# A change to a kernel

A Trainium2 kernel in raw Bass. Each change is traced through the code before it is run; then its result is given, and at the end why.

## The inputs

From the reference program:

~~~python
kernel_name = 'mk_gps_d1_gnn_r8_b8ba03'
~~~

The reference program's inputs, by name, type and shape:

~~~text
x: float32 [6250, 256]
src: int32 [206250]
dst: int32 [206250]
L0_gnn_W: float32 [2, 4, 512, 256]
L0_gnn_envW: float32 [2, 256, 4]
L0_gnn_envb: float32 [2, 4]
L0_mix_w_qkv: float32 [1536, 256]
L0_mix_w_out: float32 [256, 512]
L0_mix_b_out: float32 [256]
L0_ffn_attention_mask: float32 [8, 1, 1, 512]
L0_ffn_wr: float32 [256, 1]
L0_ffn_br: float32 [1]
L0_ffn_w1: float32 [256, 1024]
L0_ffn_b1: float32 [1024]
L0_ffn_w2: float32 [1024, 256]
L0_ffn_b2: float32 [256]
~~~

## The kernel

This version passes the check below. Parts that the changes do not touch are left out, as marked.

~~~python
import concourse.bass as bass
from concourse import mybir
from contextlib import ExitStack
import numpy as np
P = 128
N = 6250
D = 256
E = 206250
TG = 7
NT = TG * TG
NP = NT * P
GR = TG * P
HR = GR // 2
EXPERTS = 4
H = 1024
KV = 1024
HEAD = 64
EPS = 1e-5
F = 2048
BITS, ROW_BITS = 18, 11
EP = 125
EC = E // EP
CB = 13
NODE = (1 << CB) - 1
KEY_BASE = 0x40000000
KEY_PAD = 0x44000000
SPARE = 7168
A_ROWS = SPARE + (1 << (BITS - CB))
TURN = F // P
TURNS = E // F
LAST = -(-(E - TURNS * F) // P)
TOPK = N // 2 - 1
CH = 5
CHUNKS = CH * CH
SLOTS = CHUNKS * P
LIST_SPARE = 4096
FH = CH * P // 2
def before(j, ring):
    if j >= ring:
        return j - ring + 1
    return max(i for i in range(TG) if i % ring == j % ring) - TG + 1
def ge(eng, sem, value, nop=False):
    if not (isinstance(value, int) and value <= 0):
        eng.wait_ge(sem, value)
        if nop and not isinstance(value, int):
            eng.nop(nofuse=True)
def build(nc, x, src, dst, gw, envw, envb, wkv, wq, wo, bo, wr, br, w1, b1, w2, b2, out):
    f32, i32, f16 = mybir.dt.float32, mybir.dt.int32, mybir.dt.float16
    ALU = mybir.AluOpType
    ACT = mybir.ActivationFunctionType
    AX = mybir.AxisListType.X
    ctx = ExitStack()
    with ctx:
        def sb(name, shape, dt):
            return ctx.enter_context(nc.sbuf_tensor(name, shape, dt))
        def sem(name):
            return ctx.enter_context(nc.semaphore(name))
        def sems(name, n):
            return [sem(f"{name}{i}") for i in range(n)]
        def dram(name, shape, dt):
            return nc.dram_tensor(name, shape, dt).ap()
        class Carver:
            def __init__(self, base):
                self.base, self.at = base, 0
            def __call__(self, n, dt=f32):
                a = self.base[:, self.at:self.at + n]
                self.at += n
                assert self.at <= self.base.shape[1]
                return a if dt == f32 else a.bitcast(dt)
        ZW = NT * D
# ... lines 71 to 86 left out
        ones_f = sb("ones_f", [P, P], f32)
        tri = sb("tri", [P, P], f32)
# ... lines 89 to 100 left out
        wcol = sb("wcol", [P, NT], f32)
        bound = sb("bound", [P, 2 * TG], i32)
        ps = ctx.enter_context(nc.psum_tensor("ps", [P, 8, 512], f32))
# ... lines 104 to 134 left out
        xn2 = c(TG * D).rearrange("p (j d) -> p j d", j=TG)
        base = c(TG * D).rearrange("p (j d) -> p j d", j=TG)
        wr_sb, junk = c(D), c(D)
        br_sb = c(1)
# ... lines 139 to 144 left out
        xg = c(CH * D).rearrange("p (j d) -> p j d", j=CH)
        bg = c(CH * D).rearrange("p (j d) -> p j d", j=CH)
        yo = c(CH * D).rearrange("p (j d) -> p j d", j=CH)
        yt = c(2 * D).rearrange("p (j d) -> p j d", j=2)
        fj, fw = c(D), c(CH)
        u_t, cand, t1, take = c(1, i32), c(1, i32), c(1, i32), c(1, i32)
        hits, part = c(NT), c(1)
        gt, eq, cum, tot, scan, sel = c(NT), c(NT), c(NT), c(NT), c(NT), c(NT)
        ntot = c(1)
        nid, slot_i, skip_i = c(NT, i32), c(NT, i32), c(NT, i32)
        pad_ids = c(SLOTS - TOPK, i32)
        idx = c(CHUNKS, i32)
        cur_g, cur_s = c(CH, i32), c(CH, i32)
        A = dram("A", [A_ROWS << CB, 1], f16)
        A_tiles = A[0:NP << CB, :].rearrange("(ct p r) o -> p ct (r o)", p=P, r=NODE + 1)
        zero_rows = zs1[:].rearrange("p t s d -> p (t s d)")[:, 0:NP]
# ... lines 161 to 163 left out
        invd = dram("invd", [1, NP], f32)
        xn2d = dram("xn2d", [NP + P, D], f32)
        d_last, d_carry = dram("d_last", [P, 1], f32), dram("d_carry", [P, 1], f32)
        chosen = dram("chosen", [LIST_SPARE + NP, 1], i32)
        def rows(t):
            return t.rearrange("(n p) d -> p n d", p=P)
        consts = sem("consts")
# ... lines 171 to 174 left out
        zero_made, a_zeroed = sem("zero_made"), sem("a_zeroed")
# ... lines 176 to 189 left out
        w_done, acc_init, acc_done = sem("w_done"), sem("acc_init"), sem("acc_done")
        zn_ready, hi2_done, lo2_done, zn_st = sem("zn_ready"), sem("hi2_done"), sem("lo2_done"), sems("zn_st", 4)
        inv_st, inv_ld, xp_ld = sem("inv_st"), sem("inv_ld"), sems("xp_ld", TG)
        x1_done, var2_ready, std2_ready, end_ready = sem("x1_done"), sem("var2_ready"), sem("std2_ready"), sem("end_ready")
        end_st = sems("end_st", TG)
        wcol_ready, wcol_cut, cand_ready, counted, cnt_read = sem("wcol_ready"), sem("wcol_cut"), sem("cand_ready"), sem("counted"), sem("cnt_read")
        slots_ready, list_st, list_in, pads_st = sem("slots_ready"), sem("list_st"), sem("list_in"), sem("pads_st")
        idx_cp = sem("idx_cp")
        g_in, f_t, f_tc, h_done, h_act, y_done, y_read, yo_ready, y_st = (
            sems("g_in", CH), sem("f_t"), sem("f_tc"), sem("h_done"), sem("h_act"), sem("y_done"), sem("y_read"), sem("yo_ready"), sems("y_st", CH))
        fw_ready = sem("fw_ready")
        NSTEP = [0]
        T_ORDER = [(4, 5), (6,), (0, 1), (2, 3)]
        TB = len(T_ORDER)
        def bank(b, n=1):
            return ps[:, b:b + n, :].rearrange("p b c -> p (b c)")
        ps_sort = bank(0, 4)
# ... lines 207 to 215 left out
        def groups(eng, body, last_apart=False):
            body(0)
            with eng.Fori(1, TG - 1 if last_apart else TG) as g:
                body(g)
            if last_apart:
                body(TG - 1)
        @block.sync
        def _(sp):
# ... lines 224 to 244 left out
            def loads(g):
                for j in range(TG):
                    ge(sp, xn_done, g * TG - TG + j + 1, nop=True)
                    sp.dma_start(x_in[:, j, :], rows(x)[:, g * TG + j, :]).then_inc(x_ld[j], 16)
            def stores(g):
                for j in range(TG):
                    ge(sp, xn_done, g * TG + j + 1, nop=True)
                    sp.dma_start(rows(zd[0])[:, g * TG + j, :], xn[:, j, :]).then_inc(xn_st[j], 16)
                    ge(sp, xT_copied, g * TG + j + 1, nop=True)
                    sp.dma_start(xTd[:, g * TG + j, :], xnT[:, j, :]).then_inc(xT_st[j], 16)
# ... lines 255 to 264 left out
            def mix_loads(g):
                for j in range(TG):
                    ge(sp, xp_ready, g * TG - TG + j + 1, nop=True)
                    if isinstance(g, int) and g == 0:
                        sp.wait_ge(kv_done, NT)
                    sp.dma_start(x_in[:, j, :], rows(x)[:, g * TG + j, :]).then_inc(x_ld[j], 16)
                    sp.dma_start(xnT[:, j, :], xTd[:, g * TG + j, :]).then_inc(x_ld[j], 16)
            def mix_stores(g):
                for j in range(TG):
                    ge(sp, xp_ready, g * TG + j + 1, nop=True)
                    sp.dma_start(rows(xpd)[:, g * TG + j, :], xn[:, j, :]).then_inc(xp_st[j], 16)
# ... lines 276 to 294 left out
                def ends(g):
                    for j in range(TG):
                        ge(sp, end_ready, g * TG + j + 1, nop=True)
                        sp.dma_start(rows(xn2d[0:NP, :])[:, g * TG + j, :], xn2[:, j, :]).then_inc(end_st[j], 16)
                        sp.dma_start(rows(out[0:NP, :])[:, g * TG + j, :], base[:, j, :]).then_inc(end_st[j], 16)
                def z_loads(g, js):
                    for j in js:
                        ge(sp, acc_init, NT * l + g * TG - TG + j + 1, nop=True)
                        sp.dma_start(z_in[:, j, :], rows(zd[l])[:, g * TG + j, :]).then_inc(z_ld[j], 16)
# ... lines 304 to 335 left out
            sp.wait_ge(a_used, 4 * TG * TG)
            sp.wait_ge(w_done, 2 * NT)
            sp.dma_start(w2_sb, w2).then_inc(ffn_in, 16)
            sp.dma_start(b1_sb, b1).then_inc(ffn_in, 16)
            sp.dma_start(b2_sb, b2).then_inc(ffn_in, 16)
            sp.wait_ge(slots_ready, 2)
            sp.dma_start(chosen[TOPK:SLOTS, :].rearrange("s o -> o s"), pad_ids[0:1, :]).then_inc(pads_st, 16)
            sp.dma_start(xn2d[NP:NP + P, :], xn2[:, 0, :]).then_inc(pads_st, 16)
            sp.dma_start(out[NP:NP + P, :], xn2[:, 0, :]).then_inc(pads_st, 16)
            sp.wait_ge(pads_st, 48)
            sp.wait_ge(list_st, 16 * NT)
            sp.dma_start(idx, chosen[0:SLOTS, :].rearrange("(p c) o -> p (c o)", p=P)).then_inc(list_in, 16)
        @block.gpsimd
        def _(pool):
            nc.gpsimd.memset(ones_f[:], 1.0).then_inc(order_in, 1)
            pool.wait_ge(order_in, 1)
            nc.gpsimd.affine_select(out=ident[:], in_=ones_f[:], compare_op=ALU.is_equal, fill=0.0, base=0,
                                    pattern=[[-1, P]], channel_multiplier=1).then_inc(consts, 1)
            nc.gpsimd.iota(qid, pattern=[[0, 1]], base=0, channel_multiplier=1).then_inc(consts, 1)
            nc.gpsimd.iota(pos, pattern=[[1, F]], base=0, channel_multiplier=F,
                           allow_small_or_imprecise_dtypes=True).then_inc(consts, 1)
            nc.gpsimd.iota(same, pattern=[[1, F]], base=0, channel_multiplier=F).then_inc(consts, 1)
            nc.gpsimd.affine_select(out=tri[:], in_=ones_f[:], compare_op=ALU.is_ge, fill=0.0, base=0,
                                    pattern=[[1, P]], channel_multiplier=-1).then_inc(consts, 1)
            pool.wait_ge(a_zeroed, 16 * NT)
            pool.wait_ge(lists_ready, 2)
            by_turn = addr[:].rearrange("p (m q) -> p q m", q=P)
            by_turn_cnt = cnt16[:].rearrange("p (m q) -> p q m", q=P)
            cp = [0]
            def turn(i, s, n=TURN, sem_=None, q=None):
                q = 2 * i + s if q is None else q
                nc.gpsimd.tensor_copy(cur_addr[:, s, 0:n], by_turn[:, q, 0:n]).then_inc(idx_cp, 1)
                nc.gpsimd.tensor_copy(cur_cnt[:, s, 0:n], by_turn_cnt[:, q, 0:n]).then_inc(idx_cp, 1)
                ge(pool, idx_cp, 2 * q + 2, nop=True)
                for m in range(n):
                    nc.gpsimd.indirect_dma_start(A, bass.IndirectOffsetOnAxis(ap=cur_addr[:, s, m:m + 1], axis=0),
                                                 cur_cnt[:, s, m:m + 1], None).then_inc(scat[s] if sem_ is None else sem_, 16)
            def pair(i):
                for s in (0, 1):
                    if not (isinstance(i, int) and i == 0):
                        ge(pool, scat[s], 16 * TURN * i, nop=True)
                        pool.sem_inc(landed, 1)
                    turn(i, s)
            pair(0)
            with pool.Fori(1, TURNS // 2) as i:
                pair(i)
            pool.wait_ge(scat[0], 16 * TURN * (TURNS // 2))
            pool.sem_inc(landed, 1)
            turn(0, 0, LAST, scat[2], TURNS)
            pool.wait_ge(scat[1], 16 * TURN * (TURNS // 2))
            pool.sem_inc(landed, 1)
            pool.wait_ge(scat[2], 16 * LAST)
            pool.sem_inc(landed, 1)
            pool.wait_ge(wcol_ready, 1)
            nc.gpsimd.affine_select(out=wcol[:, NT - 1:NT], in_=wcol[:, NT - 1:NT], compare_op=ALU.is_ge,
                                    fill=-3.0e38, base=N - 1 - (NT - 1) * P, pattern=[[0, 1]],
                                    channel_multiplier=-1).then_inc(wcol_cut, 1)
            nc.gpsimd.iota(nid, pattern=[[P, NT]], base=0, channel_multiplier=1).then_inc(wcol_cut, 1)
            nc.gpsimd.iota(skip_i, pattern=[[P, NT]], base=LIST_SPARE, channel_multiplier=1).then_inc(wcol_cut, 1)
            nc.gpsimd.iota(pad_ids, pattern=[[1, SLOTS - TOPK]], base=NP, channel_multiplier=0).then_inc(wcol_cut, 1)
            pool.wait_ge(slots_ready, 1)
            for t in range(NT):
                nc.gpsimd.indirect_dma_start(chosen, bass.IndirectOffsetOnAxis(ap=slot_i[:, t:t + 1], axis=0),
                                             nid[:, t:t + 1], None).then_inc(list_st, 16)
            pool.wait_ge(list_in, 16)
            for j in range(TG):
                pool.wait_ge(end_st[j], 32 * TG)
            CP0 = 2 * TURNS + 2
            def gathers(g):
                ge(pool, h_done, 16 * g, nop=True)
                ge(pool, yo_ready, CH * g, nop=True)
                nc.gpsimd.tensor_copy(cur_g, idx[:, bass.ds(g * CH, CH)]).then_inc(idx_cp, 1)
                ge(pool, idx_cp, CP0 + 2 * g + 1, nop=True)
                for j in range(CH):
                    nc.gpsimd.indirect_dma_start(xg[:, j, :], None, xn2d,
                                                 bass.IndirectOffsetOnAxis(ap=cur_g[:, j:j + 1], axis=0)).then_inc(g_in[j], 16)
                    nc.gpsimd.indirect_dma_start(bg[:, j, :], None, out,
                                                 bass.IndirectOffsetOnAxis(ap=cur_g[:, j:j + 1], axis=0)).then_inc(g_in[j], 16)
            def scatters(g):
                if not (isinstance(g, int) and g == 0):
                    for j in range(CH):
                        ge(pool, y_st[j], 16 * g, nop=True)
                nc.gpsimd.tensor_copy(cur_s, idx[:, bass.ds(g * CH, CH)]).then_inc(idx_cp, 1)
                ge(pool, idx_cp, CP0 + 2 * g + 2, nop=True)
                for j in range(CH):
                    ge(pool, yo_ready, CH * g + j + 1, nop=True)
                    nc.gpsimd.indirect_dma_start(out, bass.IndirectOffsetOnAxis(ap=cur_s[:, j:j + 1], axis=0),
                                                 yo[:, j, :], None).then_inc(y_st[j], 16)
            gathers(0)
            scatters(0)
            with pool.Fori(1, CH) as g:
                gathers(g)
                scatters(g)
            for j in range(CH):
                pool.wait_ge(y_st[j], 16 * CH)
        @block.scalar
        def _(act):
            act.wait_ge(zero_made, 1)
            with act.Fori(0, NT) as t:
                act.dma_start(A_tiles[:, t, 0:NP], zero_rows).then_inc(a_zeroed, 16)
            a = sum(range(1, ROW_BITS + 1)) % 2
            c = 0
            for k in range(ROW_BITS + 1, BITS + 1):
                for stages in (k - ROW_BITS, ROW_BITS):
                    c += 1
                    act.wait_ge(tposed, 2 * c - 1)
                    nc.scalar.copy(keys[1 - a][:, 0:F // 2], ps_sort[:, 0:F // 2]).then_inc(half_copied, 1)
                    a = (a + 1 + stages) % 2
            act.wait_ge(a_zeroed, 16 * NT)
            def deviations(g):
                act.wait_ge(var_ready, g + 1)
                nc.scalar.activation(std[:], mv[:, :, 1], ACT.Sqrt, bias=eps[:]).then_inc(std_ready, 1)
            def first(g, more=True):
                for s in range(TG + 2):
                    if s == 5 and more:
# ... lines 451 to 483 left out
            for l in range(2):
                def layer(g):
                    G = g + TG * l
# ... lines 487 to 517 left out
                        act.wait_ge(var2_ready, g + 1)
                        nc.scalar.activation(std[:], mv[:, :, 1], ACT.Sqrt, bias=eps[:]).then_inc(std2_ready, 1)
                groups(act, layer)
            def ffn(g):
                for j in range(CH):
                    act.wait_ge(f_t, CH * g + j + 1)
                    nc.scalar.copy(x2T[:, :, j * P:(j + 1) * P],
                                   ps_T[:, j % 2, :].rearrange("p (k r) -> p k r", k=2)).then_inc(f_tc, 1)
                for half in range(2):
                    for m in range(8):
                        q = half * 8 + m
                        act.wait_ge(h_done, 16 * g + q + 1)
                        if q == 0:
                            ge(act, y_done, CH * g)
                        nc.scalar.activation(hT[:, m, half * FH:(half + 1) * FH], bank(q % 2)[:, 0:FH],
                                             ACT.Gelu_apprx_tanh, bias=b1_sb[:, m:m + 1]).then_inc(h_act, 1)
            act.wait_ge(ffn_in, 96)
            ffn(0)
            with act.Fori(1, CH) as g:
                ffn(g)
        @block.vector
        def _(dve):
            base_n, k_n = [0], [0]
            def link(ins):
                k_n[0] += 1
                ins.then_inc(step, 1)
                dve.wait_ge(step, base_n[0] + k_n[0])
            def linked(body, count=TG, last_apart=False):
                start = base_n[0] + k_n[0]
                base_n[0], k_n[0] = start, 0
                body(0)
                per = k_n[0]
                looped = count - 1 if last_apart else count
                with dve.Fori(1, looped) as g:
                    base_n[0], k_n[0] = start + g * per, 0
                    body(g)
                    assert k_n[0] == per
                base_n[0], k_n[0] = start + looped * per, 0
                if last_apart:
                    body(count - 1, False)
            I = lambda ap: ap.bitcast(i32)
# ... lines 559 to 586 left out
            for k in range(1, BITS + 1):
# ... lines 588 to 600 left out
                K = keys[a[0]]
# ... lines 602 to 614 left out
            K = keys[0]
# ... lines 616 to 718 left out
            def mix(g):
                for j in range(TG):
                    n = g * TG + j
                    dve.wait_ge(mix_done, n + 1)
                    ge(dve, xp_st[j], 16 * g)
                    link(nc.vector.tensor_tensor(xn[:, j, :], bank(j % 4)[:, 0:D], x_in[:, j, :], ALU.add))
                    nc.vector.tensor_tensor(xn[:, j, :], xn[:, j, :], bo_sb, ALU.add).then_inc(xp_ready, 1)
            dve.wait_ge(lo_done, NT)
            linked(mix)
            for l in range(2):
                def layer(g):
                    G = g + TG * l
# ... lines 731 to 785 left out
                    if l == 1:
# ... lines 787 to 794 left out
                        for j in range(TG):
                            ge(dve, end_st[j], 32 * g)
                            link(nc.vector.tensor_scalar(xn2[:, j, :], x1[:, j, :], mv[:, j, 0:1], rstd[:, j:j + 1],
                                                         ALU.subtract, ALU.mult))
                            nc.vector.tensor_tensor(base[:, j, :], x1[:, j, :], xn2[:, j, :], ALU.add).then_inc(end_ready, 1)
                            link(nc.vector.tensor_tensor_reduce(junk, xn2[:, j, :], wr_sb, 1.0, 0.0, ALU.mult, ALU.add,
                                                                red[:, 3, j:j + 1]))
                        link(nc.vector.tensor_scalar(wcol[:, bass.ds(g * TG, TG)], red[:, 3, :], br_sb, None, ALU.add))
                linked(layer)
            nc.vector.sem_inc(wcol_ready, 1)
            dve.wait_ge(wcol_cut, 4)
            for j in range(TG):
                dve.wait_ge(end_st[j], 32 * TG)
            link(nc.vector.memset(xn2[:, 0, :], 0.0))
            link(nc.vector.memset(u_t, 0))
            asked = [0]
            def as_float(u, target):
                link(nc.vector.tensor_scalar(t1, u, 31, 0x7FFFFFFF, ALU.arith_shift_right, ALU.bitwise_and))
                link(nc.vector.tensor_tensor(target, t1, u, ALU.bitwise_xor))
                link(nc.vector.tensor_scalar(target, target, -1, None, ALU.bitwise_xor))
            def count(target, op):
                link(nc.vector.tensor_scalar(hits, wcol[:], target.bitcast(f32), None, op, ALU.add, accum_out=part))
                nc.vector.sem_inc(cand_ready, 1)
                asked[0] += 1
                dve.wait_ge(counted, asked[0])
            for b in range(31, -1, -1):
                bit = (1 << b) if b < 31 else -(1 << 31)
                link(nc.vector.tensor_scalar(cand, u_t, bit, None, ALU.bitwise_or))
                as_float(cand, take)
                count(take, ALU.is_ge)
                link(nc.vector.tensor_scalar(t1, bank(5)[:, 0:1], TOPK - 0.5, float(bit), ALU.is_ge, ALU.mult))
                link(nc.vector.tensor_tensor(u_t, u_t, t1, ALU.bitwise_or))
            as_float(u_t, take)
            thr = take.bitcast(f32)
            count(take, ALU.is_gt)
            link(nc.vector.tensor_copy(ntot, bank(5)[:, 0:1]))
            link(nc.vector.tensor_scalar(ntot, ntot, -1.0, float(TOPK), ALU.mult, ALU.add))
            link(nc.vector.tensor_scalar(gt, wcol[:], thr, None, ALU.is_gt))
            link(nc.vector.tensor_scalar(eq, wcol[:], thr, None, ALU.is_equal))
            def ranks(flags, into):
                nc.vector.sem_inc(cand_ready, 1)
                asked[0] += 1
                dve.wait_ge(counted, asked[0])
                link(nc.vector.tensor_copy(tot, bank(6)[:, 64:64 + NT]))
                link(nc.vector.tensor_tensor_scan(scan, tot, tot, 0.0, ALU.add, ALU.bypass))
                link(nc.vector.tensor_tensor(scan, scan, tot, ALU.subtract))
                link(nc.vector.tensor_tensor(into, bank(6)[:, 0:NT], scan, ALU.add))
            ranks(eq, cum)
            link(nc.vector.tensor_scalar(cum, cum, ntot, None, ALU.is_le))
            link(nc.vector.tensor_tensor(eq, eq, cum, ALU.mult))
            link(nc.vector.tensor_tensor(sel, eq, gt, ALU.add))
            ranks(sel, cum)
            link(nc.vector.tensor_scalar(slot_i, cum, -1.0, None, ALU.add))
            link(nc.vector.tensor_scalar(hits, sel, -1.0, 1.0, ALU.mult, ALU.add))
            link(nc.vector.tensor_copy(I(tot), hits))
            link(nc.vector.copy_predicated(slot_i, I(tot), skip_i))
            nc.vector.sem_inc(slots_ready, 2)
            def ffn(g):
                ge(dve, yo_ready, CH * g)
                for j in range(CH):
                    dve.wait_ge(g_in[j], 32 * (g + 1))
                    link(nc.vector.tensor_tensor_reduce(fj, xg[:, j, :], wr_sb, 1.0, 0.0, ALU.mult, ALU.add, fw[:, j:j + 1]))
                link(nc.vector.tensor_scalar(fw, fw, br_sb, None, ALU.add))
                for j in range(CH):
                    dve.wait_ge(y_done, CH * g + j + 1)
                    ge(dve, y_st[j], 16 * g)
                    ge(dve, yo_ready, CH * g + (j - 1 if j >= 2 else 0))
                    nc.vector.tensor_tensor(yt[:, j % 2, :], bank(2 + j % 2)[:, 0:D], b2_sb, ALU.add).then_inc(y_read, 1)
                    dve.wait_ge(y_read, CH * g + j + 1)
                    nc.vector.scalar_tensor_tensor(yo[:, j, :], yt[:, j % 2, :], fw[:, j:j + 1], bg[:, j, :],
                                                   ALU.mult, ALU.add).then_inc(yo_ready, 1)
            dve.wait_ge(ffn_in, 96)
            start = base_n[0] + k_n[0]
            base_n[0], k_n[0] = start, 0
            ffn(0)
            per = k_n[0]
            with dve.Fori(1, CH) as g:
                base_n[0], k_n[0] = start + g * per, 0
                ffn(g)
        @block.tensor
        def _(pe):
            pe.wait_ge(consts, 1)
            a = sum(range(1, ROW_BITS + 1)) % 2
            c = 0
            def turn_over(K):
                pe.wait_ge(order_out, c)
                for m in range(F // P):
                    last = nc.tensor.transpose(ps_sort[:, m * P:(m + 1) * P], K[:, m * P:(m + 1) * P], ident[:])
                    if m % (F // P // 2) == F // P // 2 - 1:
                        last.then_inc(tposed, 1)
            for k in range(ROW_BITS + 1, BITS + 1):
                for stages in (k - ROW_BITS, ROW_BITS):
# ... lines 887 to 946 left out
            for l in range(2):
# ... lines 948 to 951 left out
                def aggregate(g, b, between=None):
                    G = g + TG * l
# ... lines 954 to 969 left out
                def layer(g):
                    G = g + TG * l
# ... lines 972 to 986 left out
                    def experts(j):
                        ge(pe, acc_done, G * TG + before(j, 2))
                        if j == 1:
                            pe.wait_ge(lg_read, G + 1)
                        for b in range(2):
                            q = slice(b * 512, (b + 1) * 512)
                            for i, kc in enumerate((2, 3, 0, 1)):
                                if b == 0 and i == 2:
                                    pe.wait_ge(agg_evac, 4 * G + (2 if j < 3 else 4))
                                w = zT[:, j, (kc - 2) * P:(kc - 1) * P] if kc >= 2 else aggT[:, kc, j * P:(j + 1) * P]
                                last = nc.tensor.matmul(ps_out[j % 2][:, q], w, gw_sb[:, kc, q], start=(i == 0), stop=(i == 3))
                        last.then_inc(w_done, 1)
                    aggregate(g, 0, logits)
                    if isinstance(g, int) and g == 0:
# ... lines 1001 to 1004 left out
                    for j in range(3, TG):
                        experts(j)
                groups(pe, layer)
            def summed(n):
                pe.wait_ge(cand_ready, n)
            for n in range(33):
                summed(n + 1)
                nc.tensor.matmul(bank(5)[:, 0:1], ones_f[:], part, start=True, stop=True).then_inc(counted, 1)
            for n, flags in ((33, eq), (34, sel)):
                summed(n + 1)
                nc.tensor.matmul(bank(6)[:, 0:NT], tri[:], flags, start=True, stop=True)
                nc.tensor.matmul(bank(6)[:, 64:64 + NT], ones_f[:], flags, start=True, stop=True).then_inc(counted, 1)
            pe.wait_ge(ffn_in, 96)
            def ffn(g):
                for j in range(CH):
                    pe.wait_ge(g_in[j], 32 * (g + 1))
                    ge(pe, f_tc, CH * g + (j - 1 if j >= 2 else 0))
                    for kc in range(2):
                        last = nc.tensor.transpose(ps_T[:, j % 2, kc * P:(kc + 1) * P], xg[:, j, kc * P:(kc + 1) * P], ident[:])
                    last.then_inc(f_t, 1)
                pe.wait_ge(f_tc, CH * (g + 1))
                for half in range(2):
                    for m in range(8):
                        q = half * 8 + m
                        ge(pe, h_act, 16 * g + q - 1)
                        for kc in range(2):
                            last = nc.tensor.matmul(bank(q % 2)[:, 0:FH], w1_sb[:, kc, m * P:(m + 1) * P],
                                                    x2T[:, kc, half * FH:(half + 1) * FH], start=(kc == 0), stop=(kc == 1))
                        last.then_inc(h_done, 1)
                for j in range(CH):
                    pe.wait_ge(h_act, 16 * g + (8 if j < 2 else 16))
                    ge(pe, y_read, CH * g + (j - 1 if j >= 2 else 0))
                    for m in range(8):
                        last = nc.tensor.matmul(bank(2 + j % 2)[:, 0:D], hT[:, m, j * P:(j + 1) * P], w2_sb[:, m, :],
                                                start=(m == 0), stop=(m == 7))
                    last.then_inc(y_done, 1)
            ffn(0)
            with pe.Fori(1, CH) as g:
                ffn(g)
def kernel(**inputs):
    import numpy as np
    import concourse.bacc as bacc
    from concourse import mybir
    from concourse.bass_utils import run_bass_kernel_spmd
    def arr(name):
        return np.asarray(inputs[name])
    def pieces(w, n):
        return w.reshape(n, P, -1).transpose(1, 0, 2)
    x = np.zeros((NP, D), np.float32)
    x[:N] = arr("x")
    W = arr("L0_gnn_W")
    wqkv = arr("L0_mix_w_qkv")
    envw = arr("L0_gnn_envW")
    laid = {
        "x": x, "src": arr("src"), "dst": arr("dst"),
        "gw": np.stack([pieces(W[l].transpose(1, 0, 2).reshape(2 * D, EXPERTS * D), 4) for l in range(2)]),
        "envw": envw.reshape(2, 2, P, EXPERTS).transpose(2, 0, 1, 3),
        "envb": np.broadcast_to(arr("L0_gnn_envb")[None], (P, 2, EXPERTS)),
        "wkv": pieces(wqkv[512:].T, 2),
        "wq": pieces(wqkv[:512], 4),
        "wo": pieces(arr("L0_mix_w_out").T, 4),
        "bo": np.broadcast_to(arr("L0_mix_b_out")[None], (P, D)),
        "wr": np.broadcast_to(arr("L0_ffn_wr").reshape(1, D), (P, D)),
        "br": np.broadcast_to(arr("L0_ffn_br").reshape(1, 1), (P, 1)),
        "w1": pieces(arr("L0_ffn_w1"), 2),
        "b1": arr("L0_ffn_b1").reshape(8, P).T,
        "w2": pieces(arr("L0_ffn_w2"), 8),
        "b2": np.broadcast_to(arr("L0_ffn_b2")[None], (P, D)),
    }
    nc = bacc.Bacc("TRN2", target_bir_lowering=False, num_devices=1)
    arrays, args = {}, []
    for name, a in laid.items():
        a = np.ascontiguousarray(a)
        arrays[f"in_{name}"] = a
        args.append(nc.dram_tensor(f"in_{name}", a.shape, mybir.dt.from_np(a.dtype), kind="ExternalInput").ap())
    args.append(nc.dram_tensor("out_0", (NP + P, D), mybir.dt.float32, kind="ExternalOutput").ap())
    build(nc, *args)
    r = run_bass_kernel_spmd(nc, [arrays], core_ids=[0])
    return r.results[0]["out_0"][:N]
~~~

## The check

Each version is built for the chip and then run in the instruction-level simulator with its race detector on. The run must end, and the outputs must be finite and agree with the reference within bounds. A version can fail by a data race, a semaphore race, a deadlock, NaN or inf, wrong values, a read of memory that it has not written, or a refusal by the build. The simulator fills memory that was never written with NaN and refuses most reads of bytes that still belong to an earlier tile.

## Change 1, to the kernel above

~~~diff
--- before.py
+++ after.py
@@ -33,7 +33,7 @@
 CH = 5
 CHUNKS = CH * CH
 SLOTS = CHUNKS * P
-LIST_SPARE = 4096
+DIGIT = 4
 FH = CH * P // 2
 def before(j, ring):
     if j >= ring:
@@ -147,12 +147,19 @@
         yo = c(CH * D).rearrange("p (j d) -> p j d", j=CH)
         yt = c(2 * D).rearrange("p (j d) -> p j d", j=2)
         fj, fw = c(D), c(CH)
-        u_t, cand, t1, take = c(1, i32), c(1, i32), c(1, i32), c(1, i32)
-        hits, part = c(NT), c(1)
+        CN = (1 << DIGIT) - 1
+        u_t, digit, thr_i = c(1, i32), c(1, i32), c(1, i32)
+        ladder, cand, t1 = c(CN, i32), c(CN, i32), c(CN, i32)
+        hits, part, met = c(CN * NT), c(CN), c(CN)
+        digit_f = c(1)
         gt, eq, cum, tot, scan, sel = c(NT), c(NT), c(NT), c(NT), c(NT), c(NT)
         ntot = c(1)
-        nid, slot_i, skip_i = c(NT, i32), c(NT, i32), c(NT, i32)
-        pad_ids = c(SLOTS - TOPK, i32)
+        slot_i, slot_p, slot_c = c(NT, i32), c(NT, i32), c(NT, i32)
+        nid, at_p, at_c = c(NT), c(NT), c(NT)
+        places, chunks = c(P), c(CHUNKS)
+        pads = c(CHUNKS)
+        is_p = c(TG * P).rearrange("p (t r) -> p t r", t=TG), c(TG * P).rearrange("p (t r) -> p t r", t=TG)
+        is_c = c(NT * CHUNKS).rearrange("p (t r) -> p t r", t=NT)
         idx = c(CHUNKS, i32)
         cur_g, cur_s = c(CH, i32), c(CH, i32)
         A = dram("A", [A_ROWS << CB, 1], f16)
@@ -164,7 +171,6 @@
         invd = dram("invd", [1, NP], f32)
         xn2d = dram("xn2d", [NP + P, D], f32)
         d_last, d_carry = dram("d_last", [P, 1], f32), dram("d_carry", [P, 1], f32)
-        chosen = dram("chosen", [LIST_SPARE + NP, 1], i32)
         def rows(t):
             return t.rearrange("(n p) d -> p n d", p=P)
         consts = sem("consts")
@@ -192,12 +198,11 @@
         inv_st, inv_ld, xp_ld = sem("inv_st"), sem("inv_ld"), sems("xp_ld", TG)
         x1_done, var2_ready, std2_ready, end_ready = sem("x1_done"), sem("var2_ready"), sem("std2_ready"), sem("end_ready")
         end_st = sems("end_st", TG)
-        wcol_ready, wcol_cut, cand_ready, counted, cnt_read = sem("wcol_ready"), sem("wcol_cut"), sem("cand_ready"), sem("counted"), sem("cnt_read")
-        slots_ready, list_st, list_in, pads_st = sem("slots_ready"), sem("list_st"), sem("list_in"), sem("pads_st")
+        list_consts, is_p_ready, is_p_used, idx_ready, fj_done = sem("list_consts"), sem("is_p_ready"), sem("is_p_used"), sem("idx_ready"), sem("fj_done")
+        wcol_ready, wcol_cut, cand_ready, counted = sem("wcol_ready"), sem("wcol_cut"), sem("cand_ready"), sem("counted")
         idx_cp = sem("idx_cp")
         g_in, f_t, f_tc, h_done, h_act, y_done, y_read, yo_ready, y_st = (
             sems("g_in", CH), sem("f_t"), sem("f_tc"), sem("h_done"), sem("h_act"), sem("y_done"), sem("y_read"), sem("yo_ready"), sems("y_st", CH))
-        fw_ready = sem("fw_ready")
         NSTEP = [0]
         T_ORDER = [(4, 5), (6,), (0, 1), (2, 3)]
         TB = len(T_ORDER)
@@ -338,13 +343,6 @@
             sp.dma_start(w2_sb, w2).then_inc(ffn_in, 16)
             sp.dma_start(b1_sb, b1).then_inc(ffn_in, 16)
             sp.dma_start(b2_sb, b2).then_inc(ffn_in, 16)
-            sp.wait_ge(slots_ready, 2)
-            sp.dma_start(chosen[TOPK:SLOTS, :].rearrange("s o -> o s"), pad_ids[0:1, :]).then_inc(pads_st, 16)
-            sp.dma_start(xn2d[NP:NP + P, :], xn2[:, 0, :]).then_inc(pads_st, 16)
-            sp.dma_start(out[NP:NP + P, :], xn2[:, 0, :]).then_inc(pads_st, 16)
-            sp.wait_ge(pads_st, 48)
-            sp.wait_ge(list_st, 16 * NT)
-            sp.dma_start(idx, chosen[0:SLOTS, :].rearrange("(p c) o -> p (c o)", p=P)).then_inc(list_in, 16)
         @block.gpsimd
         def _(pool):
             nc.gpsimd.memset(ones_f[:], 1.0).then_inc(order_in, 1)
@@ -357,7 +355,7 @@
             nc.gpsimd.iota(same, pattern=[[1, F]], base=0, channel_multiplier=F).then_inc(consts, 1)
             nc.gpsimd.affine_select(out=tri[:], in_=ones_f[:], compare_op=ALU.is_ge, fill=0.0, base=0,
                                     pattern=[[1, P]], channel_multiplier=-1).then_inc(consts, 1)
-            pool.wait_ge(a_zeroed, 16 * NT)
+            pool.wait_ge(a_zeroed, 16 * (NT + 2))
             pool.wait_ge(lists_ready, 2)
             by_turn = addr[:].rearrange("p (m q) -> p q m", q=P)
             by_turn_cnt = cnt16[:].rearrange("p (m q) -> p q m", q=P)
@@ -386,46 +384,60 @@
             pool.sem_inc(landed, 1)
             pool.wait_ge(scat[2], 16 * LAST)
             pool.sem_inc(landed, 1)
+            pool.wait_ge(w_done, 2 * NT)
+            nc.gpsimd.iota(nid, pattern=[[P, NT]], base=0, channel_multiplier=1,
+                           allow_small_or_imprecise_dtypes=True).then_inc(list_consts, 1)
+            nc.gpsimd.iota(places, pattern=[[1, P]], base=0, channel_multiplier=0,
+                           allow_small_or_imprecise_dtypes=True).then_inc(list_consts, 1)
+            nc.gpsimd.iota(chunks, pattern=[[1, CHUNKS]], base=0, channel_multiplier=0,
+                           allow_small_or_imprecise_dtypes=True).then_inc(list_consts, 1)
+            nc.gpsimd.iota(ladder, pattern=[[1, CN]], base=1, channel_multiplier=0).then_inc(list_consts, 1)
+            nc.gpsimd.iota(pads, pattern=[[P, CHUNKS]], base=NP - TOPK, channel_multiplier=1,
+                           allow_small_or_imprecise_dtypes=True).then_inc(list_consts, 1)
+            pool.wait_ge(list_consts, 5)
+            nc.gpsimd.affine_select(out=pads, in_=pads, compare_op=ALU.is_ge, fill=0.0, base=-TOPK,
+                                    pattern=[[P, CHUNKS]], channel_multiplier=1).then_inc(list_consts, 1)
             pool.wait_ge(wcol_ready, 1)
             nc.gpsimd.affine_select(out=wcol[:, NT - 1:NT], in_=wcol[:, NT - 1:NT], compare_op=ALU.is_ge,
                                     fill=-3.0e38, base=N - 1 - (NT - 1) * P, pattern=[[0, 1]],
                                     channel_multiplier=-1).then_inc(wcol_cut, 1)
-            nc.gpsimd.iota(nid, pattern=[[P, NT]], base=0, channel_multiplier=1).then_inc(wcol_cut, 1)
-            nc.gpsimd.iota(skip_i, pattern=[[P, NT]], base=LIST_SPARE, channel_multiplier=1).then_inc(wcol_cut, 1)
-            nc.gpsimd.iota(pad_ids, pattern=[[1, SLOTS - TOPK]], base=NP, channel_multiplier=0).then_inc(wcol_cut, 1)
-            pool.wait_ge(slots_ready, 1)
-            for t in range(NT):
-                nc.gpsimd.indirect_dma_start(chosen, bass.IndirectOffsetOnAxis(ap=slot_i[:, t:t + 1], axis=0),
-                                             nid[:, t:t + 1], None).then_inc(list_st, 16)
-            pool.wait_ge(list_in, 16)
             for j in range(TG):
                 pool.wait_ge(end_st[j], 32 * TG)
+            pool.wait_ge(idx_ready, 1)
             CP0 = 2 * TURNS + 2
-            def gathers(g):
-                ge(pool, h_done, 16 * g, nop=True)
-                ge(pool, yo_ready, CH * g, nop=True)
+            def gather(i, rows_, into, j):
+                nc.gpsimd.indirect_dma_start(into[:, j, :], None, rows_,
+                                             bass.IndirectOffsetOnAxis(ap=i[:, j:j + 1], axis=0)).then_inc(g_in[j], 16)
+            def features(g):
+                ge(pool, f_t, CH * g, nop=True)
+                ge(pool, fj_done, g, nop=True)
+                for j in range(CH):
+                    ge(pool, g_in[j], 32 * g, nop=True)
                 nc.gpsimd.tensor_copy(cur_g, idx[:, bass.ds(g * CH, CH)]).then_inc(idx_cp, 1)
                 ge(pool, idx_cp, CP0 + 2 * g + 1, nop=True)
                 for j in range(CH):
-                    nc.gpsimd.indirect_dma_start(xg[:, j, :], None, xn2d,
-                                                 bass.IndirectOffsetOnAxis(ap=cur_g[:, j:j + 1], axis=0)).then_inc(g_in[j], 16)
-                    nc.gpsimd.indirect_dma_start(bg[:, j, :], None, out,
-                                                 bass.IndirectOffsetOnAxis(ap=cur_g[:, j:j + 1], axis=0)).then_inc(g_in[j], 16)
-            def scatters(g):
+                    gather(cur_g, xn2d, xg, j)
+            def results(g, more=True):
                 if not (isinstance(g, int) and g == 0):
                     for j in range(CH):
                         ge(pool, y_st[j], 16 * g, nop=True)
                 nc.gpsimd.tensor_copy(cur_s, idx[:, bass.ds(g * CH, CH)]).then_inc(idx_cp, 1)
-                ge(pool, idx_cp, CP0 + 2 * g + 2, nop=True)
+                ge(pool, idx_cp, CP0 + 2 * g + (3 if more else 2), nop=True)
                 for j in range(CH):
                     ge(pool, yo_ready, CH * g + j + 1, nop=True)
                     nc.gpsimd.indirect_dma_start(out, bass.IndirectOffsetOnAxis(ap=cur_s[:, j:j + 1], axis=0),
                                                  yo[:, j, :], None).then_inc(y_st[j], 16)
-            gathers(0)
-            scatters(0)
-            with pool.Fori(1, CH) as g:
-                gathers(g)
-                scatters(g)
+                    if more:
+                        gather(cur_g, out, bg, j)
+            features(0)
+            for j in range(CH):
+                gather(cur_g, out, bg, j)
+            features(1)
+            results(0)
+            with pool.Fori(1, CH - 1) as g:
+                features(g + 1)
+                results(g)
+            results(CH - 1, False)
             for j in range(CH):
                 pool.wait_ge(y_st[j], 16 * CH)
         @block.scalar
@@ -433,6 +445,8 @@
             act.wait_ge(zero_made, 1)
             with act.Fori(0, NT) as t:
                 act.dma_start(A_tiles[:, t, 0:NP], zero_rows).then_inc(a_zeroed, 16)
+            for rows_ in (xn2d, out):
+                act.dma_start(rows_[NP:NP + P, :], zero_rows.bitcast(f32)[:, 0:D]).then_inc(a_zeroed, 16)
             a = sum(range(1, ROW_BITS + 1)) % 2
             c = 0
             for k in range(ROW_BITS + 1, BITS + 1):
@@ -441,7 +455,7 @@
                     act.wait_ge(tposed, 2 * c - 1)
                     nc.scalar.copy(keys[1 - a][:, 0:F // 2], ps_sort[:, 0:F // 2]).then_inc(half_copied, 1)
                     a = (a + 1 + stages) % 2
-            act.wait_ge(a_zeroed, 16 * NT)
+            act.wait_ge(a_zeroed, 16 * (NT + 2))
             def deviations(g):
                 act.wait_ge(var_ready, g + 1)
                 nc.scalar.activation(std[:], mv[:, :, 1], ACT.Sqrt, bias=eps[:]).then_inc(std_ready, 1)
@@ -518,11 +532,13 @@
                         act.wait_ge(var2_ready, g + 1)
                         nc.scalar.activation(std[:], mv[:, :, 1], ACT.Sqrt, bias=eps[:]).then_inc(std2_ready, 1)
                 groups(act, layer)
-            def ffn(g):
+            def x2_copies(g):
                 for j in range(CH):
                     act.wait_ge(f_t, CH * g + j + 1)
+                    ge(act, h_done, 16 * g)
                     nc.scalar.copy(x2T[:, :, j * P:(j + 1) * P],
                                    ps_T[:, j % 2, :].rearrange("p (k r) -> p k r", k=2)).then_inc(f_tc, 1)
+            def ffn(g, more=True):
                 for half in range(2):
                     for m in range(8):
                         q = half * 8 + m
@@ -531,10 +547,14 @@
                             ge(act, y_done, CH * g)
                         nc.scalar.activation(hT[:, m, half * FH:(half + 1) * FH], bank(q % 2)[:, 0:FH],
                                              ACT.Gelu_apprx_tanh, bias=b1_sb[:, m:m + 1]).then_inc(h_act, 1)
+                if more:
+                    x2_copies(g + 1)
             act.wait_ge(ffn_in, 96)
+            x2_copies(0)
             ffn(0)
-            with act.Fori(1, CH) as g:
+            with act.Fori(1, CH - 1) as g:
                 ffn(g)
+            ffn(CH - 1, False)
         @block.vector
         def _(dve):
             base_n, k_n = [0], [0]
@@ -802,61 +822,75 @@
                         link(nc.vector.tensor_scalar(wcol[:, bass.ds(g * TG, TG)], red[:, 3, :], br_sb, None, ALU.add))
                 linked(layer)
             nc.vector.sem_inc(wcol_ready, 1)
-            dve.wait_ge(wcol_cut, 4)
-            for j in range(TG):
-                dve.wait_ge(end_st[j], 32 * TG)
-            link(nc.vector.memset(xn2[:, 0, :], 0.0))
+            dve.wait_ge(wcol_cut, 1)
+            dve.wait_ge(list_consts, 6)
             link(nc.vector.memset(u_t, 0))
             asked = [0]
-            def as_float(u, target):
-                link(nc.vector.tensor_scalar(t1, u, 31, 0x7FFFFFFF, ALU.arith_shift_right, ALU.bitwise_and))
-                link(nc.vector.tensor_tensor(target, t1, u, ALU.bitwise_xor))
+            def as_float(u, n, target):
+                link(nc.vector.tensor_scalar(t1[:, 0:n], u, 31, 0x7FFFFFFF, ALU.arith_shift_right, ALU.bitwise_and))
+                link(nc.vector.tensor_tensor(target, t1[:, 0:n], u, ALU.bitwise_xor))
                 link(nc.vector.tensor_scalar(target, target, -1, None, ALU.bitwise_xor))
-            def count(target, op):
-                link(nc.vector.tensor_scalar(hits, wcol[:], target.bitcast(f32), None, op, ALU.add, accum_out=part))
+            def summed():
                 nc.vector.sem_inc(cand_ready, 1)
                 asked[0] += 1
                 dve.wait_ge(counted, asked[0])
-            for b in range(31, -1, -1):
-                bit = (1 << b) if b < 31 else -(1 << 31)
-                link(nc.vector.tensor_scalar(cand, u_t, bit, None, ALU.bitwise_or))
-                as_float(cand, take)
-                count(take, ALU.is_ge)
-                link(nc.vector.tensor_scalar(t1, bank(5)[:, 0:1], TOPK - 0.5, float(bit), ALU.is_ge, ALU.mult))
-                link(nc.vector.tensor_tensor(u_t, u_t, t1, ALU.bitwise_or))
-            as_float(u_t, take)
-            thr = take.bitcast(f32)
-            count(take, ALU.is_gt)
-            link(nc.vector.tensor_copy(ntot, bank(5)[:, 0:1]))
-            link(nc.vector.tensor_scalar(ntot, ntot, -1.0, float(TOPK), ALU.mult, ALU.add))
-            link(nc.vector.tensor_scalar(gt, wcol[:], thr, None, ALU.is_gt))
+            w3 = wcol[:].unsqueeze(1).to_broadcast([P, CN, NT])
+            h3 = hits.rearrange("p (c t) -> p c t", c=CN)
+            for b in range(32 - DIGIT, -1, -DIGIT):
+                link(nc.vector.tensor_scalar(cand, ladder, b, None, ALU.logical_shift_left))
+                link(nc.vector.tensor_tensor(cand, cand, u_t.to_broadcast([P, CN]), ALU.bitwise_or))
+                as_float(cand, CN, cand)
+                link(nc.vector.tensor_tensor(h3, w3, cand.bitcast(f32).unsqueeze(2).to_broadcast([P, CN, NT]), ALU.is_ge))
+                link(nc.vector.reduce_sum(part, h3, AX))
+                summed()
+                link(nc.vector.tensor_scalar(met, bank(5)[:, 0:CN], TOPK - 0.5, None, ALU.is_ge, ALU.add, accum_out=digit_f))
+                link(nc.vector.tensor_copy(digit, digit_f))
+                link(nc.vector.tensor_scalar(digit, digit, b, None, ALU.logical_shift_left))
+                link(nc.vector.tensor_tensor(u_t, u_t, digit, ALU.bitwise_or))
+            as_float(u_t, 1, thr_i)
+            thr = thr_i.bitcast(f32)
+            link(nc.vector.tensor_scalar(gt, wcol[:], thr, None, ALU.is_gt, ALU.add, accum_out=part[:, 0:1]))
             link(nc.vector.tensor_scalar(eq, wcol[:], thr, None, ALU.is_equal))
-            def ranks(flags, into):
-                nc.vector.sem_inc(cand_ready, 1)
-                asked[0] += 1
-                dve.wait_ge(counted, asked[0])
+            def offsets():
                 link(nc.vector.tensor_copy(tot, bank(6)[:, 64:64 + NT]))
                 link(nc.vector.tensor_tensor_scan(scan, tot, tot, 0.0, ALU.add, ALU.bypass))
                 link(nc.vector.tensor_tensor(scan, scan, tot, ALU.subtract))
-                link(nc.vector.tensor_tensor(into, bank(6)[:, 0:NT], scan, ALU.add))
-            ranks(eq, cum)
+            summed()
+            link(nc.vector.tensor_scalar(ntot, bank(5)[:, 0:1], -1.0, float(TOPK), ALU.mult, ALU.add))
+            offsets()
+            link(nc.vector.tensor_tensor(cum, bank(6)[:, 0:NT], scan, ALU.add))
             link(nc.vector.tensor_scalar(cum, cum, ntot, None, ALU.is_le))
             link(nc.vector.tensor_tensor(eq, eq, cum, ALU.mult))
             link(nc.vector.tensor_tensor(sel, eq, gt, ALU.add))
-            ranks(sel, cum)
+            summed()
+            offsets()
+            link(nc.vector.tensor_tensor(cum, bank(6)[:, 0:NT], scan, ALU.add))
+            link(nc.vector.tensor_tensor(cum, cum, sel, ALU.mult))
             link(nc.vector.tensor_scalar(slot_i, cum, -1.0, None, ALU.add))
-            link(nc.vector.tensor_scalar(hits, sel, -1.0, 1.0, ALU.mult, ALU.add))
-            link(nc.vector.tensor_copy(I(tot), hits))
-            link(nc.vector.copy_predicated(slot_i, I(tot), skip_i))
-            nc.vector.sem_inc(slots_ready, 2)
+            link(nc.vector.tensor_scalar(slot_p, slot_i, P - 1, None, ALU.bitwise_and))
+            link(nc.vector.tensor_scalar(slot_c, slot_i, 7, None, ALU.arith_shift_right))
+            link(nc.vector.tensor_copy(at_p, slot_p))
+            link(nc.vector.tensor_copy(at_c, slot_c))
+            link(nc.vector.tensor_tensor(is_c, chunks.unsqueeze(1).to_broadcast([P, NT, CHUNKS]),
+                                         at_c.unsqueeze(2).to_broadcast([P, NT, CHUNKS]), ALU.is_equal))
+            link(nc.vector.tensor_tensor(is_c, is_c, nid.unsqueeze(2).to_broadcast([P, NT, CHUNKS]), ALU.mult))
+            for i in range(TG):
+                ge(dve, is_p_used, i - 1)
+                nc.vector.tensor_tensor(is_p[i % 2], places.unsqueeze(1).to_broadcast([P, TG, P]),
+                                        at_p[:, i * TG:(i + 1) * TG].unsqueeze(2).to_broadcast([P, TG, P]),
+                                        ALU.is_equal).then_inc(is_p_ready, 1)
+            dve.wait_ge(is_p_used, TG)
+            nc.vector.tensor_tensor(idx, bank(7)[:, 0:CHUNKS], pads, ALU.add).then_inc(idx_ready, 1)
             def ffn(g):
                 ge(dve, yo_ready, CH * g)
                 for j in range(CH):
-                    dve.wait_ge(g_in[j], 32 * (g + 1))
+                    dve.wait_ge(g_in[j], 32 * g + 16)
                     link(nc.vector.tensor_tensor_reduce(fj, xg[:, j, :], wr_sb, 1.0, 0.0, ALU.mult, ALU.add, fw[:, j:j + 1]))
-                link(nc.vector.tensor_scalar(fw, fw, br_sb, None, ALU.add))
+                nc.vector.tensor_scalar(fw, fw, br_sb, None, ALU.add).then_inc(fj_done, 1)
+                dve.wait_ge(fj_done, g + 1)
                 for j in range(CH):
                     dve.wait_ge(y_done, CH * g + j + 1)
+                    dve.wait_ge(g_in[j], 32 * (g + 1))
                     ge(dve, y_st[j], 16 * g)
                     ge(dve, yo_ready, CH * g + (j - 1 if j >= 2 else 0))
                     nc.vector.tensor_tensor(yt[:, j % 2, :], bank(2 + j % 2)[:, 0:D], b2_sb, ALU.add).then_inc(y_read, 1)
@@ -864,13 +898,7 @@
                     nc.vector.scalar_tensor_tensor(yo[:, j, :], yt[:, j % 2, :], fw[:, j:j + 1], bg[:, j, :],
                                                    ALU.mult, ALU.add).then_inc(yo_ready, 1)
             dve.wait_ge(ffn_in, 96)
-            start = base_n[0] + k_n[0]
-            base_n[0], k_n[0] = start, 0
-            ffn(0)
-            per = k_n[0]
-            with dve.Fori(1, CH) as g:
-                base_n[0], k_n[0] = start + g * per, 0
-                ffn(g)
+            linked(ffn, CH)
         @block.tensor
         def _(pe):
             pe.wait_ge(consts, 1)
@@ -1005,23 +1033,32 @@
                     for j in range(3, TG):
                         experts(j)
                 groups(pe, layer)
-            def summed(n):
-                pe.wait_ge(cand_ready, n)
-            for n in range(33):
-                summed(n + 1)
-                nc.tensor.matmul(bank(5)[:, 0:1], ones_f[:], part, start=True, stop=True).then_inc(counted, 1)
-            for n, flags in ((33, eq), (34, sel)):
-                summed(n + 1)
-                nc.tensor.matmul(bank(6)[:, 0:NT], tri[:], flags, start=True, stop=True)
-                nc.tensor.matmul(bank(6)[:, 64:64 + NT], ones_f[:], flags, start=True, stop=True).then_inc(counted, 1)
+            rounds = 32 // DIGIT
+            for n in range(rounds):
+                pe.wait_ge(cand_ready, n + 1)
+                nc.tensor.matmul(bank(5)[:, 0:CN], ones_f[:], part, start=True, stop=True).then_inc(counted, 1)
+            pe.wait_ge(cand_ready, rounds + 1)
+            nc.tensor.matmul(bank(5)[:, 0:1], ones_f[:], part[:, 0:1], start=True, stop=True)
+            nc.tensor.matmul(bank(6)[:, 0:NT], tri[:], eq, start=True, stop=True)
+            nc.tensor.matmul(bank(6)[:, 64:64 + NT], ones_f[:], eq, start=True, stop=True).then_inc(counted, 1)
+            pe.wait_ge(cand_ready, rounds + 2)
+            nc.tensor.matmul(bank(6)[:, 0:NT], tri[:], sel, start=True, stop=True)
+            nc.tensor.matmul(bank(6)[:, 64:64 + NT], ones_f[:], sel, start=True, stop=True).then_inc(counted, 1)
+            for i in range(TG):
+                pe.wait_ge(is_p_ready, i + 1)
+                for t in range(TG):
+                    last = nc.tensor.matmul(bank(7)[:, 0:CHUNKS], is_p[i % 2][:, t, :], is_c[:, i * TG + t, :],
+                                            start=(i == 0 and t == 0), stop=(i == TG - 1 and t == TG - 1))
+                last.then_inc(is_p_used, 1)
             pe.wait_ge(ffn_in, 96)
-            def ffn(g):
+            def x2_transposes(g):
                 for j in range(CH):
-                    pe.wait_ge(g_in[j], 32 * (g + 1))
+                    pe.wait_ge(g_in[j], 32 * g + 16)
                     ge(pe, f_tc, CH * g + (j - 1 if j >= 2 else 0))
                     for kc in range(2):
                         last = nc.tensor.transpose(ps_T[:, j % 2, kc * P:(kc + 1) * P], xg[:, j, kc * P:(kc + 1) * P], ident[:])
                     last.then_inc(f_t, 1)
+            def ffn(g, more=True):
                 pe.wait_ge(f_tc, CH * (g + 1))
                 for half in range(2):
                     for m in range(8):
@@ -1031,6 +1068,8 @@
                             last = nc.tensor.matmul(bank(q % 2)[:, 0:FH], w1_sb[:, kc, m * P:(m + 1) * P],
                                                     x2T[:, kc, half * FH:(half + 1) * FH], start=(kc == 0), stop=(kc == 1))
                         last.then_inc(h_done, 1)
+                if more:
+                    x2_transposes(g + 1)
                 for j in range(CH):
                     pe.wait_ge(h_act, 16 * g + (8 if j < 2 else 16))
                     ge(pe, y_read, CH * g + (j - 1 if j >= 2 else 0))
@@ -1038,9 +1077,11 @@
                         last = nc.tensor.matmul(bank(2 + j % 2)[:, 0:D], hT[:, m, j * P:(j + 1) * P], w2_sb[:, m, :],
                                                 start=(m == 0), stop=(m == 7))
                     last.then_inc(y_done, 1)
+            x2_transposes(0)
             ffn(0)
-            with pe.Fori(1, CH) as g:
+            with pe.Fori(1, CH - 1) as g:
                 ffn(g)
+            ffn(CH - 1, False)
 def kernel(**inputs):
     import numpy as np
     import concourse.bacc as bacc
~~~

### Trace

1. The hunks in order:
- `LIST_SPARE` goes and `DIGIT = 4` arrives.
- Carved buffers: `ladder`, `cand`, `t1`, `hits`, `part`, `met`, `digit`, `is_p` (two), `is_c`, `nid`, `places`, `chunks`, `pads`, `at_p`, `at_c`. `skip_i` and `pad_ids` go.
- DRAM `chosen` goes.
- Semaphores `list_consts`, `is_p_ready`, `is_p_used`, `idx_ready`, `fj_done` arrive; `slots_ready`, `list_st`, `list_in`, `pads_st`, `cnt_read`, `fw_ready` go.
- sync loses the list and pad DMAs.
- gpsimd: `a_zeroed` target grows by two DMAs, new iotas, and `gathers`/`scatters` become `features`/`results`.
- scalar: two pad-row DMAs, `x2_copies` moved ahead by one group.
- vector: 4-bit threshold search, one-hot list build, `idx` from bank 7, split `g_in` waits.
- tensor: banks 5, 6, 7 matmuls, and `x2_transposes(g + 1)` placed between the h and y matmuls.

2. Space. `hits` 735, `is_p` 1792, `is_c` 1225 and the small ones add roughly 4000 words to the carved region. Its base width is in a left-out part, so no total can be formed. The new iotas wait on `w_done >= 2 * NT`; what memory lies under them is also not printed.

3. Pad rows. `zero_rows` is f16 of width 6272, so its f32 view holds 3136 words and `[:, 0:D]` fits. The two extra DMAs make `16 * (NT + 2)` = 816, matching both printed waits. Rows 6272 to 6399 of `xn2d` and `out` are zeroed, and gpsimd has waited 816 before any gather reads them.

4. Threshold search. Does `digit` hold the right nibble? `ladder` is 1..15, shifted by `b` = 28, 24, ..., 0, ORed into `u_t`, mapped by `as_float`. The predicate is monotone over the ladder, so the number of met candidates is the nibble. At b = 28 the candidates run from bits 0xEFFFFFFF (negative, finite) to 0x70000000 (finite). `digit` passes through `tensor_copy` to int32 before the shift. Every dependent instruction is a `link`, so same-engine reads wait for completion.

5. Search counts. `summed()` runs 8 + 1 + 1 = 10 times. tensor raises `counted` 8 times, then once after eq, once after sel: 10. In round 9 bank 5 and bank 6 are written before the increment, and the vector reads come after `wait_ge(counted, 9)`. The sel matmuls wait for `cand_ready` 10, which follows the linked reads of banks 5 and 6. No simultaneous bank access remains there.

6. One-hot list. `TOPK` = 3124. An unselected node gives `slot_i` = -1, so `slot_c` = -1 and no chunk matches. A selected slot s gives place s & 127 and chunk s >> 7, at most 24. The matmul sum over 49 tiles puts the node id at `[place, chunk]`. `pads` is NP - TOPK + s where s >= TOPK, giving 6272 to 6347, inside the padded rows. For `is_p[i % 2]`, i = 2 waits `is_p_used >= 1`, i = 6 waits 5, and `dve.wait_ge(is_p_used, TG)` closes the accumulation before bank 7 is read. `start` is set only on the first of the 49, and bank 7 has no second group in between.

7. gpsimd, first trip. What is `idx_cp` at the start? 50 pairs make 100 turns, plus the last turn: 101 turns of two copies = 202, and `CP0 = 2 * TURNS + 2` = 202. `features(0)` copies `cur_g` (203) and waits `CP0 + 1` = 203. This one passes.

8. `g_in[j]` at group 0. `features(0)` issues `xg` gathers, and the `bg` gathers follow with no wait, both adding 16 to `g_in[j]`. tensor waits `g_in[j] >= 32 * g + 16` = 16, and so does vector. Can bg's increments help meet 16? The Trainium skill, on why a DMA increments by 16, says two DMAs in flight on one semaphore can fill each other's count before the first has fully landed. So the group-0 wait does not prove that `xg` landed. A semaphore race is possible here. For later groups the bg gather waits on `yo_ready`, which needs `y_done`, which follows tensor's own wait for the xg gather of the next group; that part is ordered.

9. gpsimd, second call, `features(1)`. Its waits: `f_t >= 5`, given by tensor's `x2_transposes(0)`; `fj_done >= 1`, given by vector's `ffn(0)` after five reductions; `g_in[j] >= 32`, given by the two group-0 gathers. All can be met. Then `tensor_copy(cur_g, ...)` raises `idx_cp` to 204. The next line is unchanged: `ge(pool, idx_cp, CP0 + 2 * g + 1, nop=True)`, with g = 1: 205.

10. Can anything supply the 205th? The old order was gathers(0), scatters(0), gathers(1), so the copy in group 1 was the third. The new order is features(0), features(1), results(0), so it is the second. The third copy is in `results(0)`, later on the same gpsimd stream. All printed increments of `idx_cp` are gpsimd's own, and 202 agrees with `CP0` exactly, so no spare increment exists.

11. The full table of new copies: f0 1, f1 2, r0 3, f2 4, r1 5, f3 6, r2 7, f4 8, r3 9, r4 10. `results` waits 3, 5, 7, 9 and finally 2 * 4 + 2 = 10, all exact. `features` waits 1, 3, 5, 7, 9 against 1, 2, 4, 6, 8. Only the first is met; group 1 is the first stuck one.

12. The rest of the machine at that point. tensor finishes 16 h matmul groups of `ffn(0)` and enters `x2_transposes(1)`, waiting `g_in[0] >= 48`; that gather is never issued, so it stays at 32. `y_done` never rises, vector stops at `y_done >= 1`, and scalar stops in `x2_copies(1)` on `f_t >= 6`. No engine can release gpsimd.

13. Other pipeline places, briefly. `x2_copies(g + 1)` waits `h_done >= 16 * (g + 1)`, so `x2T` is free. `linked(ffn, CH)` has five links per trip in both bodies. The finished `fw` is read only after `fj_done >= g + 1`.

14. Weighing. The wait for 205 with 204 increments holds on every schedule and stops the run in the second feature gather. The shared `g_in[j]` in group 0 comes slightly earlier but needs a particular interleaving of completions, or a detector that treats the two gathers as unordered. The certain fault ranks first, so the forecast is a hang, with the semaphore race as the alternative.

Verdict before the run: it deadlocks (chance of passing: 3 in 100).

### Result

The version failed with a semaphore race.

~~~text
SemaphoreRace: DVE (I-5590) waits for semaphore $234 g_in0 >= 16, which can be met by Pool (I-1669) (incremented it to 16) and also by Pool (I-1684) (incremented it to 32): on hardware the wait may pass after either.
~~~

## Trying a fix

Step 8 found it: the vector wait for g_in0 >= 16 (I-5590) can be met by either Pool increment, I-1669 to 16 or I-1684 to 32. A Pool wait between the two group-0 gathers orders them. Steps 9 to 11 give the idx_cp count, also mended.

~~~diff
--- before.py
+++ after.py
@@ -415,5 +415,5 @@
                     ge(pool, g_in[j], 32 * g, nop=True)
                 nc.gpsimd.tensor_copy(cur_g, idx[:, bass.ds(g * CH, CH)]).then_inc(idx_cp, 1)
-                ge(pool, idx_cp, CP0 + 2 * g + 1, nop=True)
+                ge(pool, idx_cp, CP0 + (1 if isinstance(g, int) and g == 0 else 2 * g), nop=True)
                 for j in range(CH):
                     gather(cur_g, xn2d, xg, j)
@@ -432,4 +432,5 @@
             features(0)
             for j in range(CH):
+                pool.wait_ge(g_in[j], 16)
                 gather(cur_g, out, bg, j)
             features(1)
~~~

Each group-0 bg gather now follows the xg increment that both 16-waits count, so its own increment is safe. Later bg gathers follow tensor's wait through y_done and yo_ready. The feature waits become 203, 204, 206, 208 and 210, exactly the copies made. No wait forms a cycle. The remaining risk is a fault in buffers whose placement is left out, or in the new overlap of groups, which the first message hid. Chance of passing: 83 in 100.

The patched version passed the check.

The patched version passes, so the reported race is gone and no later fault shows; it was not run on a chip. The patch cures the fault: a group-0 `bg` gather is issued only once that slot's `xg` gather has raised its full 16. It gives up the overlap of these two gathers in group 0 and keeps the rest of the change. The `idx_cp` hunk was not run alone, so the run does not separately prove that a hang lay there.

## Why change 1 failed

The deciding rule is the one that step 8 takes from the Trainium skill's DMA page: with two DMAs in flight on one semaphore, the count of one DMA does not prove that it landed. An increment that a wait did not count is safe when it is ordered after the wait, or after the increments that the wait counted. In group 0 the `bg` increment was ordered after neither. Tensor's wait in `x2_transposes(0)` had the same flaw as vector's.

Before the change both engines waited `32 * (g + 1)`, the full count of both gathers, and the next gathers waited on `yo_ready`. On a chip the early wait could let stale `xg` be read, so harm is real (not run).

The second fault, read from the code and not shown by a run, has its own rule: a wait on an engine's own counter must not ask for more increments than the stream has issued before it. Moving `features(1)` ahead of `results(0)` changed that number.

The trace in hindsight. Step 8 reached the reported cause; step 14 ranked it wrongly. It held that the race "needs a particular interleaving of completions, or a detector that treats the two gathers as unordered", and put the hang first. The two increments were in fact unordered, and the checker objects to that without a bad interleaving having to occur.

Order in the printed code also decides it. `features(1)` passes `ge(pool, fj_done, g, nop=True)` only after vector's `ffn(0)` has gone through its five `g_in[j]` waits. So the racy wait always comes before gpsimd can stick at 205.

Steps 9 to 11 hold on a recount: 204 increments against a target of 205. The first run stopped before showing this. The patched version does not have it: its targets are `CP0 + 1`, then `CP0 + 2 * g`, which match feature copies 1, 2, 4, 6, 8.

To carry over. When a change splits one full-count wait on a semaphore shared by two in-flight DMAs into a partial wait for the first, check that the second cannot be issued before the first has completed. When two faults are found, rank them by which wait the program must pass to reach the other.
